# A change to a kernel

A Trainium2 kernel in raw Bass. Each change is traced through the code before it is run; then its result is given, and at the end why.

## The inputs

The reference program's inputs, by name, type and shape:

~~~text
x: float32 [3125, 256]
src: int32 [53125]
dst: int32 [53125]
L0_gnn_ln1_w: float32 [256]
L0_gnn_ln1_b: float32 [256]
L0_gnn_ln2_w: float32 [256]
L0_gnn_ln2_b: float32 [256]
L0_gnn_wq: float32 [256, 256]
L0_gnn_bq: float32 [256]
L0_gnn_wk: float32 [256, 256]
L0_gnn_bk: float32 [256]
L0_gnn_wv: float32 [256, 256]
L0_gnn_bv: float32 [256]
L0_gnn_wskip: float32 [256, 256]
L0_gnn_bskip: float32 [256]
L0_gnn_w1: float32 [256, 512]
L0_gnn_b1: float32 [512]
L0_gnn_w2: float32 [512, 256]
L0_gnn_b2: float32 [256]
L0_ffn_Wr: float32 [256, 8]
L0_ffn_br: float32 [8]
L0_ffn_W1: float32 [8, 256, 512]
L0_ffn_b1: float32 [8, 512]
L0_ffn_W2: float32 [8, 512, 256]
L0_ffn_b2: float32 [8, 256]
L0_ffn_gamma: float32 [256]
L0_ffn_beta: float32 [256]
L1_gnn_W1: float32 [256, 256]
L1_gnn_b1: float32 [256]
L1_gnn_W2: float32 [256, 256]
L1_gnn_b2: float32 [256]
L1_gnn_a: float32 [1]
L1_ffn_Wr: float32 [256, 8]
L1_ffn_br: float32 [8]
L1_ffn_ln_g: float32 [8, 256]
L1_ffn_ln_b: float32 [8, 256]
L1_ffn_W1: float32 [8, 256, 1024]
L1_ffn_b1: float32 [8, 1024]
L1_ffn_W2: float32 [8, 1024, 256]
L1_ffn_b2: float32 [8, 256]
~~~

## The kernel

This version passes the check below. Parts that the changes do not touch are left out, as marked.

~~~python
from contextlib import ExitStack
import math
import concourse.bass as bass
from concourse import mybir
F32 = mybir.dt.float32
F16 = mybir.dt.float16
BF16 = mybir.dt.bfloat16
I32 = mybir.dt.int32
ALU = mybir.AluOpType
ACT = mybir.ActivationFunctionType
AX = mybir.AxisListType.X
P = 128
N = 3125
D = 256
KD = D // P
E = 53125
HEADS = 4
C = D // HEADS
NT = (N + P - 1) // P
TAIL = N - (NT - 1) * P
EC = (E + P - 1) // P
RING = 8
ET = ((E + NT * (P - 1)) // P + RING) // RING * RING
EXPERTS = 8
EPS = 1e-5
FAR = 1e30
# ... lines 27 to 32 stand in the diff
def at(i, n=1):
    return bass.ds(i, n)
def flat(ap):
    return ap.rearrange("p o d -> p (o d)")
class Scope:
    def __init__(self, nc, ctx, tag):
        self.nc, self.ctx, self.tag = nc, ctx, tag
        self.sems = []
# ... lines 41 to 45 left out
    def sb(self, name, shape, dt=F32):
        return self.ctx.enter_context(self.nc.sbuf_tensor(f"{name}_{self.tag}", shape, dt))
    def ps(self, name, shape, dt=F32):
        return self.ctx.enter_context(self.nc.psum_tensor(f"{name}_{self.tag}", shape, dt))
    def sem(self, name):
        self.sems.append(self.nc.alloc_semaphore(f"{name}_{self.tag}"))
        return self.sems[-1]
def chained(dve, sem):
    step = [0]
    def then(ins):
        step[0] += 1
        ins.then_inc(sem, 1)
        dve.wait_ge(sem, step[0])
    return then
def row(dram, n=D):
    return dram.rearrange("(o d) -> o d", o=1).to_broadcast([P, n])
def constants(nc, sc):
# ... lines 63 to 65 left out
         "real": sc.sb("real", [P, P]), "ident": sc.sb("ident", [P, P]), "ident_b": sc.sb("ident_b", [P, P], BF16),
         "ones_b": sc.sb("ones_b", [P, P], BF16)}
    with ExitStack() as inner:
        filled = Scope(nc, inner, "const").sem("filled")
        block = inner.enter_context(nc.Block())
        @block.gpsimd
        def _(pool):
# ... lines 73 to 77 left out
            nc.gpsimd.memset(c["ones"][:, :], 1.0).then_inc(filled, 1)
# ... lines 79 to 87 left out
def load_nodes(nc, x, X):
    with ExitStack() as ctx:
        sc = Scope(nc, ctx, "load")
        cleared, loaded = sc.sem("cleared"), sc.sem("loaded")
        block = ctx.enter_context(nc.Block())
        @block.vector
        def _(dve):
            nc.vector.memset(X[:, NT - 1, :], 0.0).then_inc(cleared, 1)
        @block.sync
        def _(sp):
            sp.dma_start(X[:, 0:NT - 1, :], x[0:(NT - 1) * P, :].rearrange("(b p) d -> p b d", p=P)).then_inc(loaded, 16)
# ... lines 99 to 114 stand in the diff
        oth_i = sc.sb("oth_i", [P, EC], I32)
        tmp_i = sc.sb("tmp_i", [P, EC], I32)
        bucket_f = sc.sb("bucket_f", [P, EC])
        pay = sc.sb("pay", [P, 3, EC])
        member = sc.sb("member", [P, NT, EC])
        running = sc.sb("running", [P, NT, EC])
        zero = sc.sb("zero", [P, 1])
        count = sc.sb("count", [P, NT])
        upto = sc.sb("upto", [P, NT])
        ti = sc.sb("ti", [P, NT], I32)
        tf = sc.sb("tf", [P, NT])
        first = sc.sb("first", [P, NT])
        offset = sc.sb("offset", [P, NT])
        pos_f = sc.sb("pos_f", [P, EC])
        tile_f = sc.sb("tile_f", [P, EC])
        lane_f = sc.sb("lane_f", [P, EC])
        bfl = sc.sb("bfl", [1, ETX])
# ... lines 132 to 137 stand in the diff
        ps = [sc.ps(f"sorted{k}", [P, 512]) for k in range(3)]
        ps_before = sc.ps("before", [P, NT])
        ps_total = sc.ps("total", [P, NT])
# ... lines 141 to 146 stand in the diff
        def _(sp):
            sp.wait_ge(padded, 2)
            for dram, tile in ((key, key_i), (other, oth_i)):
# ... lines 150 to 155 stand in the diff
            nc.vector.memset(key_i[:, :], NT * P).then_inc(padded, 1)
            nc.vector.memset(oth_i[:, :], 0).then_inc(padded, 1)
            nc.vector.memset(zero[:, :], 0.0)
            nc.vector.memset(other_of[:, ET:ETX], 0)
            nc.vector.memset(local_of[:, ET:ETX], -1.0)
            nc.vector.memset(bucket_of[:, :], 0)
            nc.vector.memset(zl[:, :], 0.0)
            then(nc.vector.memset(zr[:, :], 0.0))
            dve.wait_ge(loaded, 64)
            then(nc.vector.tensor_scalar(tmp_i[:, :], key_i[:, :], 7, None, ALU.arith_shift_right))
# ... lines 166 to 179 left out
            nc.vector.tensor_tensor(count[:, 1:NT], upto[:, 1:NT], upto[:, 0:NT - 1], ALU.subtract).then_inc(counted, 1)
            dve.wait_ge(summed, 1)
# ... lines 182 to 201 left out
                then(nc.vector.tensor_tensor(begun, consts["iota_tf"][0:1, h * half:(h + 1) * half, None].to_broadcast([1, half, NT]),
                                             first[0:1, None, :].to_broadcast([1, half, NT]), ALU.is_ge))
                then(nc.vector.tensor_reduce(bfl[:, h * half:(h + 1) * half], begun, AX, ALU.add))
            then(nc.vector.tensor_scalar(bucket_of[:, LEAD:LEAD + ETX], bfl[:, :], -1.0, None, ALU.add))
            nc.vector.sem_inc(onehots_used, 2)
            with dve.Fori(0, EC // 2) as i:
                for u in range(2):
                    j = i * 2 + u
                    dve.wait_ge(onehots_used, j + 1)
                    nc.vector.tensor_scalar(in_tile[:, u, :], consts["iota_t"][:, :], tile_f[:, at(j)], None,
                                            ALU.is_equal).then_inc(onehots, 1)
                    for k in range(3):
                        nc.vector.tensor_scalar(in_lane[:, u, k, :], consts["iota_l"][:, :], lane_f[:, at(j)],
                                                pay[:, k, at(j)], ALU.is_equal, ALU.mult).then_inc(onehots, 1)
# ... lines 216 to 223 left out
            nc.tensor.matmul(ps_before[:, :], consts["below"][:, :], count[:, :], start=True, stop=True)
            nc.tensor.matmul(ps_total[:, :], consts["ones"][:, :], count[:, :], start=True, stop=True).then_inc(summed, 1)
# ... lines 226 to 234 left out
def layer_norm(nc, tag, src, dst, gamma=None, beta=None, add_to=None):
    with ExitStack() as ctx:
        sc = Scope(nc, ctx, tag)
# ... lines 238 to 243 left out
        loaded, chain, deviated = sc.sem("loaded"), sc.sem("chain"), sc.sem("deviated")
        stats_done, aggregated, scaled = sc.sem("stats_done"), sc.sem("aggregated"), sc.sem("scaled")
        block = ctx.enter_context(nc.Block())
        @block.sync
        def _(sp):
            if gamma is not None:
                sp.dma_start(g_row[:, :], row(gamma)).then_inc(loaded, 16)
                sp.dma_start(b_row[:, :], row(beta)).then_inc(loaded, 16)
        @block.scalar
        def _(act):
            act.wait_ge(aggregated, NT + 1)
            nc.scalar.activation(rstd[:, :], moments[:, :, 1], ACT.Sqrt, bias=eps[:, 0:1]).then_inc(deviated, 1)
# ... lines 256 to 284 left out
        sc = Scope(nc, ctx, tag)
        r = sc.sb("r", [P, D])
        loaded, chain = sc.sem("loaded"), sc.sem("chain")
        block = ctx.enter_context(nc.Block())
        @block.sync
        def _(sp):
            if row_dram is not None:
                sp.dma_start(r[:, :], row(row_dram)).then_inc(loaded, 16)
        @block.vector
        def _(dve):
            if row_dram is not None:
                dve.wait_ge(loaded, 16)
            work(r, chained(dve, chain))
# ... lines 298 to 302 left out
        sc = Scope(nc, ctx, tag)
# ... lines 304 to 307 left out
        ps_turn = [sc.ps(f"turn{u}", [P, D]) for u in range(2)]
        out = [sc.ps(f"out{u}", [P, max(width, 512) if width > 256 else width]) for u in range(2)]
        loaded, stored = sc.sem("loaded"), sc.sem("stored")
        pool_placed, pe_turned, act_turned = sc.sem("pool_placed"), sc.sem("pe_turned"), sc.sem("act_turned")
        pe_projected, dve_handled = sc.sem("pe_projected"), sc.sem("dve_handled")
        block = ctx.enter_context(nc.Block())
        @block.sync
        def _(sp):
            for dram, c0 in weights:
                sp.dma_start(W[:, :, c0:c0 + dram.shape[1]], dram.rearrange("(k p) n -> p k n", p=P)).then_inc(loaded, 16)
            for dram, c0 in bias_rows:
                sp.dma_start(biases[:, c0:c0 + dram.shape[0]], row(dram, dram.shape[0])).then_inc(loaded, 16)
            if stores:
                sp.wait_ge(dve_handled, (NT + 2) * steps)
                for table, buf in stores:
                    sp.dma_start(table.rearrange("(b p) d -> p b d", p=P), buf[:, :, :]).then_inc(stored, 16)
                sp.wait_ge(stored, 16 * len(stores))
        @block.gpsimd
        def _(pool):
            def body(t0, n):
                for u in range(n):
                    pool.wait_ge(pe_turned, t0 * 2 + (u + 1) * 2)
                    nc.gpsimd.tensor_copy(placed[:, u, :], flat(source[:, at(t0 + u), :])).then_inc(pool_placed, 1)
            in_pairs(pool, body)
# ... lines 332 to 354 left out
        def _(act):
            nc.scalar.sem_inc(act_turned, 2)
            def body(t0, n):
                for u in range(n):
                    act.wait_ge(pe_turned, t0 * 2 + (u + 3) * 2)
                    act.wait_ge(pe_projected, t0 + (u + 1))
                    nc.scalar.activation(turned[:, u, :], ps_turn[u][:, :], ACT.Copy).then_inc(act_turned, 1)
            in_pairs(act, body)
# ... lines 363 to 369 left out
                    def then(ins):
                        made[0] += 1
                        ins.then_inc(dve_handled, 1)
# ... lines 373 to 378 left out
        sc = Scope(nc, ctx, tag)
        placed = sc.sb("placed", [P, 2, D])
        ps_turn = [sc.ps(f"turn{u}", [P, D]) for u in range(2)]
        pool_placed, pe_turned, act_turned = sc.sem("pool_placed"), sc.sem("pe_turned"), sc.sem("act_turned")
        block = ctx.enter_context(nc.Block())
        @block.gpsimd
        def _(pool):
            def body(t0, n):
                for u in range(n):
                    pool.wait_ge(pe_turned, t0 * 2 + (u + 1) * 2)
                    nc.gpsimd.tensor_copy(placed[:, u, :], flat(source[:, at(t0 + u), :])).then_inc(pool_placed, 1)
            in_pairs(pool, body)
        @block.tensor
        def _(pe):
            nc.tensor.sem_inc(pe_turned, 4)
            def body(t0, n):
                for u in range(n):
                    pe.wait_ge(pool_placed, t0 + (u + 1))
                    pe.wait_ge(act_turned, t0 + (u + 1))
                    for k in range(KD):
                        nc.tensor.transpose(ps_turn[u][:, k * P:(k + 1) * P], placed[:, u, k * P:(k + 1) * P],
                                            consts["ident"][:, :]).then_inc(pe_turned, 1)
            in_pairs(pe, body)
        @block.scalar
        def _(act):
            nc.scalar.sem_inc(act_turned, 2)
            def body(t0, n):
                for u in range(n):
                    act.wait_ge(pe_turned, t0 * 2 + (u + 3) * 2)
                    nc.scalar.activation(dest[:, :, at((t0 + u) * P, P)], ps_turn[u][:, :].rearrange("p (k n) -> p k n", k=KD),
                                         ACT.Copy).then_inc(act_turned, 1)
            in_pairs(act, body)
# ... lines 411 to 414 left out
SLOTS = 4
LEAD = 4
# ... lines 417 to 422 left out
def done(eng, sem, i, s, lag=0):
# ... lines 424 to 435 left out
    shape = [P, n, P]
# ... lines 437 to 439 left out
    local_of, other_of, bucket_of = edges
    with ExitStack() as ctx:
        sc = Scope(nc, ctx, "score")
        rows = sc.sb("rows", [P, RING, D])
# ... lines 444 to 451 left out
        ps_turn = [sc.ps(f"turn{u}", [P, STEP * P]) for u in range(2)]
        ps_q = [sc.ps(f"q{u}", [P, STEP * D]) for u in range(2)]
        ps_all = [sc.ps(f"all{u}", [P, STEP, HEADS * P]) for u in range(2)]
        gathered = [sc.sem(f"gathered{r}") for r in range(RING)]
        indexed, begun, cleared = sc.sem("indexed"), sc.sem("begun"), sc.sem("cleared")
        dve_onehot, pe_turned, act_turned, act_away = (sc.sem(s) for s in ("dve_onehot", "pe_turned", "act_turned", "act_away"))
# ... lines 458 to 460 left out
        block = ctx.enter_context(nc.Block())
        @block.gpsimd
        def _(pool):
            gather_rows(nc, pool, k_table, rows, index, indexed, begun, gathered)
# ... lines 465 to 470 left out
            def turn(i, s):
                u, v = s % 2, s % SLOTS
                done(act, pe_turned, i, s)
                done(act, pe_q, i, s, SLOTS)
                nc.scalar.activation(turned[:, v, :, :].rearrange("p g e -> p (g e)"), ps_turn[u][:, :],
                                     ACT.Copy).then_inc(act_turned, 1)
                done(act, pe_all, i, s, SLOTS)
                nc.scalar.activation(away[:, v, :, :].rearrange("p g e -> p (g e)"), ps_turn[u][:, :], ACT.Copy, bias=-FAR,
                                     scale=FAR).then_inc(act_away, 1)
# ... lines 480 to 493 left out
            def turn(i, s):
                u = s % 2
                done(pe, dve_onehot, i, s)
                done(pe, act_away, i, s, 2)
                for g in range(STEP):
                    tr = nc.tensor.transpose(ps_turn[u][:, g * P:(g + 1) * P], onehot[:, u, g, :], consts["ident"][:, :])
                tr.then_inc(pe_turned, 1)
# ... lines 501 to 609 left out
    local_of, other_of, bucket_of = edges
    with ExitStack() as ctx:
        sc = Scope(nc, ctx, "attend")
        rows = sc.sb("rows", [P, RING, D])
# ... lines 614 to 618 left out
        ps_turn = [sc.ps(f"turn{u}", [P, BANK]) for u in range(2)]
        ps_most = [sc.ps(f"most{u}", [P, BANK]) for u in range(2)]
        ps_sum = [[sc.ps(f"sum{u}{g}", [P, BANK]) for g in range(STEP)] for u in range(2)]
        gathered = [sc.sem(f"gathered{r}") for r in range(RING)]
        indexed, begun, cleared, each_added = sc.sem("indexed"), sc.sem("begun"), sc.sem("cleared"), sc.sem("each_added")
        dve_onehot, pe_turned, act_turned, pe_most = (sc.sem(s) for s in ("dve_onehot", "pe_turned", "act_turned", "pe_most"))
        dve_less, act_exp, dve_message, pe_summed = (sc.sem(s) for s in ("dve_less", "act_exp", "dve_message", "pe_summed"))
        block = ctx.enter_context(nc.Block())
        @block.gpsimd
        def _(pool):
            gather_rows(nc, pool, v_table, rows, index, indexed, begun, gathered)
# ... lines 630 to 635 left out
            def turn(i, s):
                u = s % 2
                done(act, pe_turned, i, s)
                done(act, pe_most, i, s, 2)
                nc.scalar.activation(turned[:, u, :, :].rearrange("p g e -> p (g e)"), ps_turn[u][:, 0:STEP * P],
                                     ACT.Copy).then_inc(act_turned, 1)
# ... lines 642 to 660 left out
            def turn(i, s):
                u = s % 2
                done(pe, dve_onehot, i, s)
                done(pe, act_turned, i, s, 2)
                for g in range(STEP):
                    tr = nc.tensor.transpose(ps_turn[u][:, g * P:(g + 1) * P], onehot[:, s % SLOTS, g, :],
                                             consts["ident"][:, :])
                tr.then_inc(pe_turned, 1)
# ... lines 669 to 749 left out
    cur = flat(total[:, at(buckets[LEAD + s * STEP + g]), 0:width])
# ... lines 751 to 753 left out
    local_of, other_of, bucket_of = edges
    with ExitStack() as ctx:
        sc = Scope(nc, ctx, tag)
        rows = sc.sb("rows", [P, RING, D + 1])
# ... lines 758 to 760 left out
        gathered = [sc.sem(f"gathered{r}") for r in range(RING)]
        indexed, begun, cleared, each_added = sc.sem("indexed"), sc.sem("begun"), sc.sem("cleared"), sc.sem("each_added")
        dve_onehot, pe_summed = sc.sem("dve_onehot"), sc.sem("pe_summed")
        block = ctx.enter_context(nc.Block())
        @block.gpsimd
        def _(pool):
            gather_rows(nc, pool, table, rows, index, indexed, begun, gathered)
        @block.scalar
        def _(act):
            for s in range(STEPS):
                copy_index(nc, index, other_of, s * STEP, s, indexed)
            with act.Fori(0, ET // RING) as i:
                for s in range(STEPS):
                    done(act, pe_summed, i, s)
                    copy_index(nc, index, other_of, i * RING + (s * STEP + RING), s, indexed)
# ... lines 776 to 809 left out
        sc = Scope(nc, ctx, "join")
        none = sc.sb("none", [P, NT, HEADS])
        chain = sc.sem("chain")
        block = ctx.enter_context(nc.Block())
# ... lines 814 to 825 left out
def divide_by_count(nc, tag, total, table=None, bias=None, slope=None, residual=None, dest=None, add_to=None):
    with ExitStack() as ctx:
        sc = Scope(nc, ctx, tag)
# ... lines 829 to 833 left out
        loaded, chain, divided, stored = sc.sem("loaded"), sc.sem("chain"), sc.sem("divided"), sc.sem("stored")
        block = ctx.enter_context(nc.Block())
        @block.sync
        def _(sp):
            if table is not None:
                sp.wait_ge(divided, 1)
                sp.dma_start(table.rearrange("(b p) d -> p b d", p=P), total[:, :, 0:D]).then_inc(stored, 16)
                sp.wait_ge(stored, 16)
            else:
                sp.dma_start(b_row[:, :], row(bias)).then_inc(loaded, 16)
                sp.dma_start(a[:, :], row(slope, 1)).then_inc(loaded, 16)
# ... lines 845 to 870 left out
    found = []
# ... lines 872 to 874 left out
        first = sc[f"first{n}"]
        one = sc[f"one{n}"]
        wide = [P, T, EXPERTS]
# ... lines 878 to 896 left out
def softmax_steps(nc, dve, then, peak, sums, x, T, exp_asked, exp_done, n):
    shape = [P, T, x.shape[2]]
    then(nc.vector.tensor_reduce(peak[:, :], x[:, :, :], AX, ALU.max))
    nc.vector.tensor_tensor(x[:, :, :], x[:, :, :], peak[:, :, None].to_broadcast(shape), ALU.subtract).then_inc(exp_asked, 1)
# ... lines 901 to 904 left out
def route_all(nc, consts, U, Wr, br, chosen, gate):
    capacity = float(math.ceil(N * 1.25 / EXPERTS))
    with ExitStack() as ctx:
        sc = Scope(nc, ctx, "route")
        wr = sc.sb("wr", [P, D, EXPERTS])
        wide = sc.sb("wide", [P, D, EXPERTS])
# ... lines 911 to 916 left out
        peak, sums = sc.sb("peak", [P, 1]), sc.sb("sums", [P, 1])
        tops = top_buffers(sc, 1)
        total = sc.ps("total", [P, D])
        loaded, chain, summed = sc.sem("loaded"), sc.sem("chain"), sc.sem("summed")
        exp_asked, exp_done = sc.sem("exp_asked"), sc.sem("exp_done")
        block = ctx.enter_context(nc.Block())
        @block.sync
        def _(sp):
            sp.dma_start(wr[:, :, :].rearrange("p d e -> p (d e)"), row(Wr.rearrange("d e -> (d e)"), D * EXPERTS)).then_inc(loaded, 16)
            sp.dma_start(br_row[:, 0, :], row(br, EXPERTS)).then_inc(loaded, 16)
        @block.tensor
        def _(pe):
            nc.tensor.matmul(total[:, :], consts["real"][:, :], U[:, NT - 1, :], start=True, stop=False)
            for t in range(NT - 1):
                mm = nc.tensor.matmul(total[:, :], consts["ones"][:, :], U[:, t, :], start=False, stop=(t == NT - 2))
            mm.then_inc(summed, 1)
        @block.scalar
        def _(act):
            for n, x in enumerate((rw, rw, two)):
                act.wait_ge(exp_asked, n + 1)
                nc.scalar.activation(x[:, :, :], x[:, :, :], ACT.Exp).then_inc(exp_done, 1)
        @block.vector
        def _(dve):
            then = chained(dve, chain)
            dve.wait_ge(loaded, 32)
            dve.wait_ge(summed, 1)
# ... lines 943 to 946 left out
            softmax_steps(nc, dve, then, peak, sums, rw, 1, exp_asked, exp_done, 1)
            then(nc.vector.tensor_scalar(load[:, :, :], rw[:, :, :], float(N), None, ALU.mult))
            then(nc.vector.tensor_scalar(over[:, :, :], load[:, :, :], capacity, None, ALU.max))
            then(nc.vector.reciprocal(over[:, :, :], over[:, :, :]))
            then(nc.vector.scalar_tensor_tensor(out=rw[:, :, :], in0=over[:, :, :], scalar=capacity, in1=rw[:, :, :],
                                                op0=ALU.mult, op1=ALU.mult))
            softmax_steps(nc, dve, then, peak, sums, rw, 1, exp_asked, exp_done, 2)
            found = top_two(nc, tops, then, consts, rw, 1)
            for n, (best, first, one) in enumerate(found):
                then(nc.vector.tensor_copy(two[:, 0, n:n + 1], best[:, :]))
# ... lines 957 to 969 stand in the diff
        def _(sp):
            sp.dma_start(br_row[:, :], row(br, EXPERTS)).then_inc(loaded, 16)
        @block.scalar
# ... lines 973 to 991 stand in the diff
    slots = min(2, experts)
    half = GW // 2
    with ExitStack() as ctx:
        sc = Scope(nc, ctx, tag)
        w1 = [sc.sb(f"w1_{s}", [P, KD, F]) for s in range(slots)]
        w2 = [sc.sb(f"w2_{s}", [P, J, D]) for s in range(slots)]
        b1c = [sc.sb(f"b1_{s}", [P, J]) for s in range(slots)]
        b2r = [sc.sb(f"b2_{s}", [P, D]) for s in range(slots)]
        gc = [sc.sb(f"gc_{s}", [P, KD]) for s in range(slots)]
        bc = [sc.sb(f"bc_{s}", [P, KD]) for s in range(slots)]
        xe = sc.sb("xe", [P, KD, GW])
        hid = sc.sb("hid", [P, J, GW])
        part = sc.sb("part", [P, 2, D])
        ps_h = [sc.ps(f"h{u}", [P, 2, 512]) for u in range(2)]
        ps_y = [sc.ps(f"y{u}", [P, D]) for u in range(2)]
        loaded = [sc.sem(f"loaded{s}") for s in range(slots)]
        weights_used, pool_x, pe_h, act_h = (sc.sem(s) for s in ("weights_used", "pool_x", "pe_h", "act_h"))
        pe_y, dve_part, dve_acc = (sc.sem(s) for s in ("pe_y", "dve_part", "dve_acc"))
        loads = 4 + (2 if affine else 0)
        xs = KD * (2 if affine else 1)
        started = sc.sem("started")
        block = ctx.enter_context(nc.Block())
        def each(eng, body, before=None, after=None):
# ... lines 1015 to 1028 left out
        def _(sp):
            def load(s, ep):
# ... lines 1031 to 1033 left out
                sp.wait_ge(weights_used, e + 1) if chosen is None else None
# ... lines 1035 to 1041 left out
                for tile, dram in lot:
                    sp.dma_start(tile, dram, allow_slow_non_contiguous=True).then_inc(loaded[s], 16)
# ... lines 1044 to 1051 left out
        def _(pool):
            def body(s, e, g, step):
# ... lines 1054 to 1057 left out
                if affine:
                    pool.wait_ge(pool_x, step * xs + KD)
                    nc.gpsimd.sem_inc(started, 1)
                    for k in range(KD):
                        nc.gpsimd.tensor_scalar(xe[:, k, :], xe[:, k, :], gc[s][:, k:k + 1], bc[s][:, k:k + 1], ALU.mult,
                                                ALU.add).then_inc(pool_x, 1)
            def before(s, ep):
                pool.wait_ge(loaded[s], ep * (16 * loads) + 16 * loads)
                nc.gpsimd.sem_inc(started, 1)
            each(pool, body, before)
        @block.tensor
        def _(pe):
            nc.tensor.sem_inc(pe_h, 2)
            def before(s, ep):
                pe.wait_ge(loaded[s], ep * (16 * loads) + 16 * loads)
                nc.tensor.sem_inc(started, 1)
            def body(s, e, g, step):
                pe.wait_ge(pool_x, step * xs + xs)
                for j in range(J):
                    pe.wait_ge(act_h, step * J + (j + 1))
# ... lines 1078 to 1081 left out
                    mm.then_inc(pe_h, 1)
                pe.wait_ge(act_h, step * J + (J + 2))
                for v in range(GT):
                    pe.wait_ge(dve_part, step * GT + (v + 1 if v == 0 else v))
                    for j in range(J):
                        mm = nc.tensor.matmul(ps_y[v % 2][:, :], hid[:, j, v * P:(v + 1) * P], w2[s][:, j, :],
                                              start=(j == 0), stop=(j == J - 1))
                    mm.then_inc(pe_y, 1)
            each(pe, body, before)
        @block.scalar
        def _(act):
            nc.scalar.sem_inc(act_h, 2)
            def before(s, ep):
                act.wait_ge(loaded[s], ep * (16 * loads) + 16 * loads)
                nc.scalar.sem_inc(started, 1)
            def body(s, e, g, step):
                for j in range(J):
                    act.wait_ge(pe_h, step * J + (j + 3))
                    nc.scalar.activation(hid[:, j, :].rearrange("p (a n) -> p a n", a=2), ps_h[j % 2][:, :, 0:half], ACT.Gelu,
                                         bias=b1c[s][:, j:j + 1]).then_inc(act_h, 1)
            each(act, body, before)
        @block.vector
        def _(dve):
            nc.vector.sem_inc(dve_part, 1)
            nc.vector.sem_inc(dve_acc, 2)
            nc.vector.sem_inc(weights_used, slots)
            def before(s, ep):
                dve.wait_ge(loaded[s], ep * (16 * loads) + 16 * loads)
                nc.vector.sem_inc(started, 1)
            def body(s, e, g, step):
                for v in range(GT):
                    dve.wait_ge(pe_y, step * GT + (v + 1))
                    dve.wait_ge(dve_acc, step * GT + (v + 2))
                    nc.vector.tensor_tensor(part[:, v % 2, :], ps_y[v % 2][:, :], b2r[s][:, :], ALU.add).then_inc(dve_part, 1)
                    dve.wait_ge(dve_part, step * GT + (v + 2))
                    cur = flat(acc[:, at(g * GT + v), :])
                    nc.vector.scalar_tensor_tensor(out=cur, in0=part[:, v % 2, :], scalar=gate(g * GT + v, e, s), in1=cur,
                                                   op0=ALU.mult, op1=ALU.add).then_inc(dve_acc, 1)
            def after(s, ep):
                dve.wait_ge(dve_acc, (ep * slots + (s + 1)) * (GROUPS * GT) + 2)
                nc.vector.sem_inc(weights_used, 1)
            each(dve, body, before, after)
def program(nc, x, src, dst, ln1_w, ln1_b, ln2_w, ln2_b, wq, bq, wk, bk, wv, bv, wskip, bskip, w1, b1, w2, b2,
# ... lines 1125 to 1130 stand in the diff
        def edge_lists(name):
# ... lines 1132 to 1138 stand in the diff
        load_nodes(nc, x, X)
        layer_norm(nc, "ln_x0", X, U)
        with ExitStack() as part:
            loc = Scope(nc, part, "att")
            Q3 = loc.sb("Q3", [P, NT, 3 * D], BF16)
            with ExitStack() as inner:
                kv = Scope(nc, inner, "kv")
                H, K, V = kv.sb("H", [P, NT, D]), kv.sb("K", [P, NT, D]), kv.sb("V", [P, NT, D])
                layer_norm(nc, "ln_1", U, H, ln1_w, ln1_b)
                q, rest = kv.sb("q", [P, 2, D]), kv.sb("rest", [P, 2, D])
                def handle(u, t, ps, biases, then, settle):
# ... lines 1150 to 1153 left out
                    cur = flat(U[:, at(t), :])
# ... lines 1155 to 1177 left out
            total = loc.sb("total", [P, NT, AW])
# ... lines 1179 to 1182 left out
        with ExitStack() as part:
            loc = Scope(nc, part, "ff1")
            H, uT = loc.sb("H", [P, NT, D]), loc.sb("uT", [P, KD, NT * P])
# ... lines 1186 to 1188 left out
        with ExitStack() as part:
            loc = Scope(nc, part, "ff2")
            uT = loc.sb("uT", [P, KD, NT * P])
            chosen, gate = loc.sb("chosen", [1, 2], I32), loc.sb("gate", [P, 2])
# ... lines 1193 to 1197 left out
        with ExitStack() as part:
            loc = Scope(nc, part, "hyper")
            H, total = loc.sb("H", [P, NT, D]), loc.sb("total", [P, NT, AW])
            layer_norm(nc, "ln_x2", X, U)
            def handle(u, t, ps, biases, then, settle):
                then(nc.vector.tensor_copy(flat(H[:, at(t), :]), ps[:, :]))
            project(nc, "conv_1", c, U, [(hW1, 0)], [], D, 1, handle, [(tables[2], H)])
            edge_sums(nc, "to_dst_1", c, tables[2], by_dst, total)
            divide_by_count(nc, "mean_1", total, table=tables[3])
            edge_sums(nc, "to_src_1", c, tables[3], by_src, total)
            divide_by_count(nc, "act_1", total, bias=hb1, slope=slope, dest=H)
            project(nc, "conv_2", c, H, [(hW2, 0)], [], D, 1, handle, [(tables[4], H)])
            edge_sums(nc, "to_dst_2", c, tables[4], by_dst, total)
            divide_by_count(nc, "mean_2", total, table=tables[5])
            edge_sums(nc, "to_src_2", c, tables[5], by_src, total)
# ... lines 1213 to 1232 stand in the diff
        "L0_ffn_gamma", "L0_ffn_beta", "L1_gnn_W1", "L1_gnn_b1", "L1_gnn_W2", "L1_gnn_b2", "L1_gnn_a", "L1_ffn_Wr",
        "L1_ffn_br", "L1_ffn_ln_g", "L1_ffn_ln_b", "L1_ffn_W1", "L1_ffn_b1", "L1_ffn_W2", "L1_ffn_b2"]
def kernel(**inputs):
    import numpy as _np
    import concourse.bacc as _bacc
    from concourse import mybir as _mybir
    from concourse.bass_utils import run_bass_kernel_spmd as _run
    nc = _bacc.Bacc("TRN2", target_bir_lowering=False, num_devices=1)
# ... lines 1241 to 1249 left out
~~~

## The check

Each version is built for the chip and then run in the instruction-level simulator with its race detector on. The run must end, and the outputs must be finite and agree with the reference within bounds. A version can fail by a data race, a semaphore race, a deadlock, NaN or inf, wrong values, a read of memory that it has not written, or a refusal by the build. The simulator fills memory that was never written with NaN and refuses most reads of bytes that still belong to an earlier tile.

## Change 1, to the kernel above

~~~diff
--- before.py
+++ after.py
@@ -27,6 +27,9 @@
 GT = 5
 GROUPS = NT // GT
 GW = GT * P
+BT = 256
+BATCHES = (2 * N + EXPERTS * (BT - 1)) // BT
+WSLOTS = 4
 ETX = ET + RING
 BANK = 512
 AW = D + HEADS
@@ -99,16 +102,7 @@
             sp.wait_ge(cleared, 1)
             sp.dma_start(X[0:TAIL, NT - 1, :], x[(NT - 1) * P:N, :]).then_inc(loaded, 16)
             sp.wait_ge(loaded, 32)
-def store_nodes(nc, X, out):
-    with ExitStack() as ctx:
-        stored = Scope(nc, ctx, "store").sem("stored")
-        block = ctx.enter_context(nc.Block())
-        @block.sync
-        def _(sp):
-            sp.dma_start(out[0:(NT - 1) * P, :].rearrange("(b p) d -> p b d", p=P), X[:, 0:NT - 1, :]).then_inc(stored, 16)
-            sp.dma_start(out[(NT - 1) * P:N, :], X[0:TAIL, NT - 1, :]).then_inc(stored, 16)
-            sp.wait_ge(stored, 32)
-def sort_edges(nc, tag, key, other, consts, local_of, other_of, bucket_of):
+def sort_edges(nc, tag, key, other, consts, local_of, other_of, bucket_of, cleared=None):
     with ExitStack() as ctx:
         sc = Scope(nc, ctx, tag)
         key_i = sc.sb("key_i", [P, EC], I32)
@@ -132,6 +126,7 @@
         in_tile = sc.sb("in_tile", [P, 2, ET], F16)
         in_lane = sc.sb("in_lane", [P, 2, 3, P], F16)
         zl = sc.sb("zl", [P, P], F16)
+        zeros = sc.sb("zeros", [P, 8 * D])
         zr = sc.sb("zr", [P, ET], F16)
         merged = sc.sb("merged", [P, ET])
         begun = running[0:1, :, :].rearrange("p b j -> p (b j)")[:, 0:NT * (ETX // 2)].rearrange("p (t b) -> p t b", b=NT)
@@ -141,6 +136,7 @@
         loaded, padded, chain = sc.sem("loaded"), sc.sem("padded"), sc.sem("chain")
         counted, summed = sc.sem("counted"), sc.sem("summed")
         onehots, onehots_used = sc.sem("onehots"), sc.sem("onehots_used")
+        zeros_made, zeroed = sc.sem("zeros_made"), sc.sem("zeroed")
         full = E // EC
         block = ctx.enter_context(nc.Block())
         @block.sync
@@ -150,6 +146,17 @@
                 sp.dma_start(tile[0:full, :], dram[0:full * EC].rearrange("(p j) -> p j", j=EC)).then_inc(loaded, 16)
                 sp.dma_start(tile[full:full + 1, 0:E - full * EC],
                              dram[full * EC:E].rearrange("(p j) -> p j", p=1)).then_inc(loaded, 16)
+            if cleared is not None:
+                sp.wait_ge(zeros_made, 1)
+                pieces = BATCHES * BT // (8 * P)
+                table = cleared[0:BATCHES * BT, :].rearrange("(n p r) d -> n p (r d)", p=P, r=8)
+                for n in range(pieces):
+                    sp.dma_start(table[n, :, :], zeros[:, :]).then_inc(zeroed, 16)
+                sp.wait_ge(zeroed, 16 * pieces)
+        @block.gpsimd
+        def _(pool):
+            if cleared is not None:
+                nc.gpsimd.memset(zeros[:, :], 0.0).then_inc(zeros_made, 1)
         @block.vector
         def _(dve):
             then = chained(dve, chain)
@@ -957,13 +964,23 @@
                 then(nc.vector.tensor_scalar(chosen[:, n:n + 1], first[0:1, :], float(EXPERTS), None, ALU.add))
             softmax_steps(nc, dve, then, peak, sums, two, 1, exp_asked, exp_done, 3)
             then(nc.vector.tensor_copy(gate[:, :], two[:, 0, :]))
-def route_each(nc, consts, logits, br, gate):
+def route_each(nc, consts, logits, br, gate, put, get, expert_of):
     with ExitStack() as ctx:
         sc = Scope(nc, ctx, "each")
         br_row = sc.sb("br_row", [P, EXPERTS])
         peak, sums = sc.sb("peak", [P, NT]), sc.sb("sums", [P, NT])
         tops = top_buffers(sc, NT)
+        member = sc.sb("member", [P, EXPERTS, NT])
+        running = sc.sb("running", [P, EXPERTS, NT])
+        zero = sc.sb("zero", [P, 1])
+        upto, count = sc.sb("upto", [P, EXPERTS]), sc.sb("count", [P, EXPERTS])
+        batches_i, batches = sc.sb("batches_i", [P, EXPERTS], I32), sc.sb("batches", [P, EXPERTS])
+        first, offset = sc.sb("first", [P, EXPERTS]), sc.sb("offset", [P, EXPERTS])
+        place, missing = sc.sb("place", [P, NT]), sc.sb("missing", [P, NT])
+        begun, begun_sum = sc.sb("begun", [1, BATCHES, EXPERTS]), sc.sb("begun_sum", [1, BATCHES])
+        ps_before, ps_total = sc.ps("before", [P, BANK]), sc.ps("total", [P, BANK])
         loaded, chain, exp_asked, exp_done = sc.sem("loaded"), sc.sem("chain"), sc.sem("exp_asked"), sc.sem("exp_done")
+        counted, summed = sc.sem("counted"), sc.sem("summed")
         block = ctx.enter_context(nc.Block())
         wide = [P, NT, EXPERTS]
         @block.sync
@@ -973,19 +990,232 @@
         def _(act):
             act.wait_ge(exp_asked, 1)
             nc.scalar.activation(logits[:, :, :], logits[:, :, :], ACT.Exp).then_inc(exp_done, 1)
+        @block.tensor
+        def _(pe):
+            pe.wait_ge(counted, 1)
+            nc.tensor.matmul(ps_before[:, 0:EXPERTS], consts["below"][:, :], count[:, :], start=True, stop=True)
+            nc.tensor.matmul(ps_total[:, 0:EXPERTS], consts["ones"][:, :], count[:, :], start=True,
+                             stop=True).then_inc(summed, 1)
         @block.vector
         def _(dve):
             then = chained(dve, chain)
+            nc.vector.memset(zero[:, :], 0.0)
             dve.wait_ge(loaded, 16)
             then(nc.vector.tensor_tensor(logits[:, :, :], logits[:, :, :], br_row[:, None, :].to_broadcast(wide), ALU.add))
             softmax_steps(nc, dve, then, peak, sums, logits, NT, exp_asked, exp_done, 1)
-            (p1, _, one1), (p2, _, one2) = top_two(nc, tops, then, consts, logits, NT)
-            then(nc.vector.tensor_tensor(sums[:, :], p1[:, :], p2[:, :], ALU.add))
+            found = top_two(nc, tops, then, consts, logits, NT)
+            then(nc.vector.tensor_tensor(sums[:, :], found[0][0][:, :], found[1][0][:, :], ALU.add))
             then(nc.vector.reciprocal(sums[:, :], sums[:, :]))
-            for p, one in ((p1, one1), (p2, one2)):
-                then(nc.vector.tensor_tensor(p[:, :], p[:, :], sums[:, :], ALU.mult))
-                then(nc.vector.tensor_tensor(one[:, :, :], one[:, :, :], p[:, :, None].to_broadcast(wide), ALU.mult))
-            then(nc.vector.tensor_tensor(gate[:, :, :], one1[:, :, :], one2[:, :, :], ALU.add))
+            for k, (prob, _, one) in enumerate(found):
+                nc.vector.tensor_tensor(gate[:, :, k], prob[:, :], sums[:, :], ALU.mult)
+                last = one[:, NT - 1, :]
+                then(nc.vector.tensor_tensor(last, last, consts["real"][:, 0:EXPERTS], ALU.mult))
+            ones = [one[:, :, :].rearrange("p t e -> p e t") for _, _, one in found]
+            then(nc.vector.tensor_tensor(member[:, :, :], ones[0], ones[1], ALU.add))
+            then(nc.vector.tensor_tensor_scan(running[:, :, :].rearrange("p e t -> p (e t)"),
+                                              member[:, :, :].rearrange("p e t -> p (e t)"),
+                                              zero[:, 0:1].to_broadcast([P, EXPERTS * NT]), 0.0, ALU.add, ALU.add))
+            then(nc.vector.tensor_copy(upto[:, :], running[:, :, NT - 1]))
+            then(nc.vector.tensor_copy(count[:, 0:1], upto[:, 0:1]))
+            nc.vector.tensor_tensor(count[:, 1:], upto[:, 1:], upto[:, 0:EXPERTS - 1], ALU.subtract).then_inc(counted, 1)
+            dve.wait_ge(summed, 1)
+            then(nc.vector.tensor_scalar(batches_i[:, :], ps_total[:, 0:EXPERTS], float(BT - 1), None, ALU.add))
+            then(nc.vector.tensor_scalar(batches_i[:, :], batches_i[:, :], BT.bit_length() - 1, None, ALU.arith_shift_right))
+            then(nc.vector.tensor_copy(batches[:, :], batches_i[:, :]))
+            then(nc.vector.tensor_tensor_scan(first[:, :], batches[:, :], zero[:, 0:1].to_broadcast([P, EXPERTS]), 0.0,
+                                              ALU.add, ALU.add))
+            then(nc.vector.tensor_tensor(first[:, :], first[:, :], batches[:, :], ALU.subtract))
+            then(nc.vector.scalar_tensor_tensor(out=offset[:, :], in0=first[:, :], scalar=float(BT),
+                                                in1=ps_before[:, 0:EXPERTS], op0=ALU.mult, op1=ALU.add))
+            then(nc.vector.tensor_tensor(offset[:, 1:], offset[:, 1:], upto[:, 0:EXPERTS - 1], ALU.subtract))
+            then(nc.vector.tensor_tensor(running[:, :, :], running[:, :, :],
+                                         offset[:, :, None].to_broadcast([P, EXPERTS, NT]), ALU.add))
+            for k in range(2):
+                then(nc.vector.tensor_tensor(member[:, :, :], running[:, :, :], ones[k], ALU.mult))
+                then(nc.vector.tensor_reduce(place[:, :], member[:, :, :].rearrange("p e t -> p t e"), AX, ALU.add))
+                then(nc.vector.tensor_scalar(missing[:, :], place[:, :], 0.0, float(BATCHES * BT + 1), ALU.is_equal, ALU.mult))
+                then(nc.vector.tensor_tensor(missing[:, :], missing[:, :], place[:, :], ALU.add))
+                then(nc.vector.tensor_scalar(put[:, :, k], missing[:, :], -1.0, None, ALU.add))
+                then(nc.vector.tensor_scalar(get[:, :, k], place[:, :], -1.0, 0.0, ALU.add, ALU.max))
+            then(nc.vector.tensor_tensor(begun[:, :, :],
+                                         consts["iota_tf"][0:1, 0:BATCHES, None].to_broadcast([1, BATCHES, EXPERTS]),
+                                         first[0:1, None, :].to_broadcast([1, BATCHES, EXPERTS]), ALU.is_ge))
+            then(nc.vector.tensor_reduce(begun_sum[:, :], begun[:, :, :], AX, ALU.add))
+            then(nc.vector.tensor_scalar(expert_of[:, :], begun_sum[:, :], -1.0, None, ALU.add))
+def run_experts(nc, consts, U, put, expert_of, params, affine, batch_in, batch_out):
+    W1, b1, W2, b2 = params
+    F = W1.shape[2]
+    J = F // P
+    V = BT // P
+    with ExitStack() as ctx:
+        sc = Scope(nc, ctx, "experts")
+        slots = range(WSLOTS)
+        w1 = [sc.sb(f"w1_{s}", [P, KD, F]) for s in slots]
+        w2 = [sc.sb(f"w2_{s}", [P, J, D]) for s in slots]
+        b1c = [sc.sb(f"b1c{s}", [P, J]) for s in slots]
+        b2r = [sc.sb(f"b2r{s}", [P, D]) for s in slots]
+        gc = [sc.sb(f"gc{s}", [P, KD]) for s in slots]
+        bc = [sc.sb(f"bc{s}", [P, KD]) for s in slots]
+        x = [sc.sb(f"x{s}", [P, V, D]) for s in slots]
+        y = [sc.sb(f"y{s}", [P, V, D]) for s in slots]
+        xe = sc.sb("xe", [P, 2, KD, BT])
+        hid = sc.sb("hid", [P, J, BT])
+        ps_turn = [sc.ps(f"turn{u}", [P, KD * BT]) for u in range(2)]
+        ps_h = [sc.ps(f"h{u}", [P, BANK]) for u in range(2)]
+        ps_y = [sc.ps(f"y{u}", [P, BANK]) for u in range(2)]
+        loads = 6
+        loaded = [sc.sem(f"loaded{s}") for s in slots]
+        x_loaded = [sc.sem(f"x_loaded{s}") for s in slots]
+        stored = [sc.sem(f"stored{s}") for s in slots]
+        scattered = sc.sem("scattered")
+        pe_turned, dve_xe, pe_h, act_h, pe_y, dve_y = (sc.sem(n) for n in (
+            "pe_turned", "dve_xe", "pe_h", "act_h", "pe_y", "dve_y"))
+        block = ctx.enter_context(nc.Block())
+        rounds = BATCHES // WSLOTS
+        def each(eng, body):
+            for s in slots:
+                body(0, s, True, False)
+            with eng.Fori(1, rounds - 1) as i:
+                for s in slots:
+                    body(i, s, False, False)
+            for s in slots:
+                body(rounds - 1, s, False, s == WSLOTS - 1)
+        def rows_of(table, n):
+            return table[at(n * BT, BT), :].rearrange("(v p) d -> p v d", p=P)
+        @block.sync
+        def _(sp):
+            def load_weights(i, s):
+                e = sp.value_load(expert_of[0:1, at(i * WSLOTS + s)], min_val=0, max_val=EXPERTS - 1)
+                for tile, dram in ((w1[s][:, :, :], W1[at(e), :, :].rearrange("o (k p) f -> p (o k) f", p=P)),
+                                   (w2[s][:, :, :], W2[at(e), :, :].rearrange("o (j p) d -> p (o j) d", p=P)),
+                                   (b1c[s][:, :], b1[at(e), :].rearrange("o (j p) -> p (o j)", p=P)),
+                                   (b2r[s][:, :], b2[at(e), :].to_broadcast([P, D])),
+                                   (gc[s][:, :], affine[0][at(e), :].rearrange("o (k p) -> p (o k)", p=P)),
+                                   (bc[s][:, :], affine[1][at(e), :].rearrange("o (k p) -> p (o k)", p=P))):
+                    sp.dma_start(tile, dram, allow_slow_non_contiguous=True).then_inc(loaded[s], 16)
+            for s in slots:
+                load_weights(0, s)
+            sp.wait_ge(scattered, 16 * 2 * NT)
+            for s in slots:
+                sp.dma_start(x[s][:, :, :], rows_of(batch_in, s)).then_inc(x_loaded[s], 16)
+            with sp.Fori(1, rounds) as i:
+                for s in slots:
+                    sp.wait_ge(dve_y, i * (WSLOTS * V) + ((s + 1 - WSLOTS) * V + V))
+                    load_weights(i, s)
+                    sp.dma_start(x[s][:, :, :], rows_of(batch_in, i * WSLOTS + s)).then_inc(x_loaded[s], 16)
+        @block.gpsimd
+        def _(pool):
+            for t in range(NT):
+                for k in range(2):
+                    pool.indirect_dma_start(batch_in, bass.IndirectOffsetOnAxis(ap=put[:, t, k:k + 1], axis=0),
+                                            U[:, t, :], None).then_inc(scattered, 16)
+            def body(i, s, first, last):
+                n = i * WSLOTS + s
+                pool.wait_ge(dve_y, i * (WSLOTS * V) + ((s + 1) * V + V))
+                pool.dma_start(rows_of(batch_out, n), y[s][:, :, :]).then_inc(stored[s], 16)
+            each(pool, body)
+            for s in slots:
+                pool.wait_ge(stored[s], 16 * rounds)
+        @block.tensor
+        def _(pe):
+            def turn(i, s):
+                u = s % 2
+                pe.wait_ge(x_loaded[s], i * 16 + 16)
+                pe.wait_ge(dve_xe, i * (WSLOTS * KD) + (s + 1) * KD)
+                for k in range(KD):
+                    for v in range(V):
+                        tr = nc.tensor.transpose(ps_turn[u][:, k * BT + v * P:k * BT + (v + 1) * P],
+                                                 x[s][:, v, k * P:(k + 1) * P], consts["ident"][:, :])
+                tr.then_inc(pe_turned, 1)
+            def body(i, s, first, last):
+                u = s % 2
+                pe.wait_ge(loaded[s], i * (16 * loads) + 16 * loads)
+                pe.wait_ge(dve_xe, i * (WSLOTS * KD) + (s + 3) * KD)
+                for j in range(J):
+                    pe.wait_ge(act_h, i * (WSLOTS * J) + (s * J + j + 1))
+                    for k in range(KD):
+                        mm = nc.tensor.matmul(ps_h[j % 2][:, 0:BT], w1[s][:, k, j * P:(j + 1) * P], xe[:, u, k, :],
+                                              start=(k == 0), stop=(k == KD - 1))
+                    mm.then_inc(pe_h, 1)
+                if s < WSLOTS - 1:
+                    turn(i, s + 1)
+                elif not last:
+                    turn(i + 1, 0)
+                pe.wait_ge(act_h, i * (WSLOTS * J) + ((s + 1) * J + 2))
+                for v in range(V):
+                    pe.wait_ge(dve_y, i * (WSLOTS * V) + (s * V + v + 1))
+                    for j in range(J):
+                        mm = nc.tensor.matmul(ps_y[v][:, 0:D], hid[:, j, v * P:(v + 1) * P], w2[s][:, j, :],
+                                              start=(j == 0), stop=(j == J - 1))
+                    mm.then_inc(pe_y, 1)
+            turn(0, 0)
+            each(pe, body)
+        @block.scalar
+        def _(act):
+            nc.scalar.sem_inc(act_h, 2)
+            def body(i, s, first, last):
+                act.wait_ge(loaded[s], i * (16 * loads) + 16 * loads)
+                for j in range(J):
+                    act.wait_ge(pe_h, i * (WSLOTS * J) + (s * J + j + 1))
+                    nc.scalar.activation(hid[:, j, :], ps_h[j % 2][:, 0:BT], ACT.Gelu, bias=b1c[s][:, j:j + 1]).then_inc(act_h, 1)
+            each(act, body)
+        @block.vector
+        def _(dve):
+            nc.vector.sem_inc(dve_xe, 2 * KD)
+            nc.vector.sem_inc(dve_y, V)
+            def scale_shift(i, s):
+                dve.wait_ge(loaded[s], i * (16 * loads) + 16 * loads)
+                dve.wait_ge(pe_turned, i * WSLOTS + (s + 1))
+                for k in range(KD):
+                    nc.vector.tensor_scalar(xe[:, s % 2, k, :], ps_turn[s % 2][:, k * BT:(k + 1) * BT], gc[s][:, k:k + 1],
+                                            bc[s][:, k:k + 1], ALU.mult, ALU.add).then_inc(dve_xe, 1)
+            def body(i, s, first, last):
+                if s < WSLOTS - 1:
+                    scale_shift(i, s + 1)
+                elif not last:
+                    scale_shift(i + 1, 0)
+                if not first:
+                    dve.wait_ge(stored[s], i * 16)
+                for v in range(V):
+                    dve.wait_ge(pe_y, i * (WSLOTS * V) + (s * V + v + 1))
+                    nc.vector.tensor_tensor(y[s][:, v, :], ps_y[v][:, 0:D], b2r[s][:, :], ALU.add).then_inc(dve_y, 1)
+            scale_shift(0, 0)
+            each(dve, body)
+def join_experts(nc, batch_out, get, gate, X, out):
+    with ExitStack() as ctx:
+        sc = Scope(nc, ctx, "join_experts")
+        rows = sc.sb("rows", [P, NT, 2, D])
+        gathered = [sc.sem(f"gathered{g}") for g in range(GROUPS)]
+        chain, joined, stored = sc.sem("chain"), sc.sem("joined"), sc.sem("stored")
+        block = ctx.enter_context(nc.Block())
+        @block.gpsimd
+        def _(pool):
+            for t in range(NT):
+                for k in range(2):
+                    pool.indirect_dma_start(rows[:, t, k, :], None, batch_out,
+                                            bass.IndirectOffsetOnAxis(ap=get[:, t, k:k + 1], axis=0)).then_inc(
+                                                gathered[t // GT], 16)
+        @block.vector
+        def _(dve):
+            then = chained(dve, chain)
+            for g in range(GROUPS):
+                dve.wait_ge(gathered[g], 16 * 2 * GT)
+                lot = rows[:, g * GT:(g + 1) * GT, :, :]
+                cur = X[:, g * GT:(g + 1) * GT, :]
+                then(nc.vector.tensor_tensor(lot, lot, gate[:, g * GT:(g + 1) * GT, :, None].to_broadcast([P, GT, 2, D]),
+                                             ALU.mult))
+                then(nc.vector.tensor_tensor(cur, cur, lot[:, :, 0, :], ALU.add))
+                nc.vector.tensor_tensor(cur, cur, lot[:, :, 1, :], ALU.add).then_inc(joined, 1)
+        @block.sync
+        def _(sp):
+            for g in range(GROUPS):
+                sp.wait_ge(joined, g + 1)
+                full = GT if g < GROUPS - 1 else GT - 1
+                b0 = g * GT
+                sp.dma_start(out[b0 * P:(b0 + full) * P, :].rearrange("(b p) d -> p b d", p=P),
+                             X[:, b0:b0 + full, :]).then_inc(stored, 16)
+            sp.dma_start(out[(NT - 1) * P:N, :], X[0:TAIL, NT - 1, :]).then_inc(stored, 16)
+            sp.wait_ge(stored, 16 * (GROUPS + 1))
 def feed_forward(nc, tag, uT, acc, F, experts, params, gate, chosen=None, affine=None):
     W1, b1, W2, b2 = params
     J = F // P
@@ -1125,6 +1355,8 @@
             fWr, fbr, fW1, fb1, fW2, fb2, gamma, beta, hW1, hb1, hW2, hb2, slope,
             mWr, mbr, ln_g, ln_b, mW1, mb1, mW2, mb2, out):
     tables = [nc.dram_tensor(f"table{n}", (NT * P, D), F32, kind="Internal").ap() for n in range(6)]
+    batch_in = nc.dram_tensor("batch_in", (BATCHES * BT + 1, D), F32, kind="Internal").ap()
+    batch_out = nc.dram_tensor("batch_out", (BATCHES * BT, D), F32, kind="Internal").ap()
     with ExitStack() as ctx:
         keep = Scope(nc, ctx, "keep")
         c = constants(nc, keep)
@@ -1132,7 +1364,7 @@
             return (keep.sb(f"{name}_local", [P, ETX]), keep.sb(f"{name}_other", [P, ETX], I32),
                     keep.sb(f"{name}_bucket", [1, LEAD + ETX + LEAD], I32))
         by_dst, by_src = edge_lists("dst"), edge_lists("src")
-        sort_edges(nc, "sort_dst", dst, src, c, by_dst[0], by_dst[1], by_dst[2])
+        sort_edges(nc, "sort_dst", dst, src, c, by_dst[0], by_dst[1], by_dst[2], cleared=batch_in)
         sort_edges(nc, "sort_src", src, dst, c, by_src[0], by_src[1], by_src[2])
         X = keep.sb("X", [P, NT, D])
         U = keep.sb("U", [P, NT, D])
@@ -1213,20 +1445,18 @@
             divide_by_count(nc, "act_2", total, bias=hb2, slope=slope, residual=U, add_to=X)
         with ExitStack() as part:
             loc = Scope(nc, part, "moe")
-            uT = loc.sb("uT", [P, KD, NT * P])
-            gate = loc.sb("gate", [P, NT, EXPERTS])
+            gate = loc.sb("gate", [P, NT, 2])
             logits = loc.sb("logits", [P, NT, EXPERTS])
+            put, get = loc.sb("put", [P, NT, 2], I32), loc.sb("get", [P, NT, 2], I32)
+            expert_of = loc.sb("expert_of", [1, BATCHES], I32)
             layer_norm(nc, "ln_x3", X, U)
             def handle(u, t, ps, biases, then, settle):
                 then(nc.vector.tensor_copy(flat(logits[:, at(t), :]), ps[:, :]))
             project(nc, "logits", c, U, [(mWr, 0)], [], EXPERTS, 1, handle, [])
-            route_each(nc, c, logits, mbr, gate)
+            route_each(nc, c, logits, mbr, gate, put, get, expert_of)
             layer_norm(nc, "ln_4", U, U)
-            turn_nodes(nc, "turn_3", c, U, uT)
-            gates = gate[:, :, :].rearrange("p t e -> p (t e)")
-            feed_forward(nc, "ffn_3", uT, X, 4 * D, EXPERTS, (mW1, mb1, mW2, mb2),
-                         lambda t, e, s: gates[:, at(t * EXPERTS + e)], affine=(ln_g, ln_b))
-        store_nodes(nc, X, out)
+            run_experts(nc, c, U, put, expert_of, (mW1, mb1, mW2, mb2), (ln_g, ln_b), batch_in, batch_out)
+            join_experts(nc, batch_out, get, gate, X, out)
 _INS = ["x", "src", "dst", "L0_gnn_ln1_w", "L0_gnn_ln1_b", "L0_gnn_ln2_w", "L0_gnn_ln2_b", "L0_gnn_wq", "L0_gnn_bq",
         "L0_gnn_wk", "L0_gnn_bk", "L0_gnn_wv", "L0_gnn_bv", "L0_gnn_wskip", "L0_gnn_bskip", "L0_gnn_w1", "L0_gnn_b1",
         "L0_gnn_w2", "L0_gnn_b2", "L0_ffn_Wr", "L0_ffn_br", "L0_ffn_W1", "L0_ffn_b1", "L0_ffn_W2", "L0_ffn_b2",
~~~

### Trace

1. Hunks in order.
- Constants: BT=256, BATCHES=(6250+8·255)//256=32, WSLOTS=4.
- `store_nodes` goes. `sort_edges` gains `cleared`, buffer `zeros` (8 KiB a partition), semaphores `zeros_made` and `zeroed`, eight DMAs on sync and a gpsimd memset.
- `route_each` gains counting buffers, PSUM `before` and `total`, semaphores `counted` and `summed`, and outputs `put`, `get`, `expert_of`.
- `run_experts` (six PSUM tiles, four weight slots) and `join_experts` are new.
- `program` adds DRAM `batch_in` (8193 rows) and `batch_out` (8192 rows), and replaces the `moe` part.

2. Zeroing. `pieces`=8192//1024=8, and `table[n]` is [128, 2048], the shape of `zeros`. The gpsimd memset increments `zeros_made`, sync waits for 1, then issues eight DMAs on disjoint rows and waits for 128. Rows 0..8191 are finite before any scatter. Row 8192 is not zeroed; `rows_of` reads at most row 31·256+255=8191, so it is never read. The second sort passes no `cleared`, and its waits disappear along with its increments. Space in the sort, from the printed tiles, is roughly 116 KiB beside the constants and edge lists, which leaves room.

3. Routing, the masks. `gate[:, :, k]` has no `then`, but nothing in this block reads it. The next instruction multiplies `one[:, NT-1, :]` by `real`, whose use in `route_all` as the stationary operand for the last tile fits a 0/1 row mask. `then` waits for that one. Rows 53..127 of tile 24 get all-zero one-hots. How `top_two` forms `one` is left out; the removed code used it as a one-hot scaled by the probability.

4. Routing, the positions. The scan runs over (e,t), 200 elements. `upto` is the running count at the end of each expert, and `count` its difference. `count[:, 0:1]` is waited for before the instruction that increments `counted`, so PE sees all of `count`. PE's second matmul increments `summed`; matmuls complete in order, so `ps_before` is ready too.

Say expert 0 has 700 rows: 700+255=955, and 955>>8=3 batches. `first` is exclusive, so expert 1 starts at batch 3. `running + first·256 + before − upto[e−1]` is a 1-based row. `offset` reads one PSUM operand only, which suits the Vector engine. `place` is 0 for a masked row only; then `put`=0+8193−1=8192 and `get`=max(−1,0)=0. All values lie far below 2^24.

The batch total is at most floor(8290/256)=32. `expert_of` counts experts with first ≤ b, minus 1: 0..7 throughout, since first[0]=0, and unused batches take expert 7, which is harmless.

5. Scatter. Does anything collide? Live rows get unique positions, so the 50 scatters write distinct rows, except that the 75 masked partitions of t=24 all name row 8192, in both the k=0 and the k=1 DMA. Nothing orders these two; the Trainium skill says DMAs on one queue are not ordered, and that of duplicate indices in one DMA one writer's data remains. The value in that row is never read, so results cannot change. Whether the detector resolves the rows of an indirect destination is not shown. This stays a possible B.

6. Do the loads see the scatters? Sync waits `scattered` ≥ 16·2·25=800, the full total, before reading `batch_in`. U is written by `ln_4` in an earlier block.

7. Sync's slot reuse. In round i, slot s, it waits for `dve_y` ≥ 8i+2(s−3)+2. At i=1, s=0 this is 4: initial 2 plus both adds of batch 0. Those adds follow `pe_y`, which follows the batch's matmuls, its transposes and (through `act_h`) its Gelus. Hence w1, w2, b1c, b2r, gc, bc and x of the slot are free. `loaded[s]` gets 96 a round and is awaited at 96(i+1), all that has been issued; `x_loaded` likewise at 16(i+1).

8. PE against DVE, with n=4i+s. `dve_xe` starts at 4.
- turn(n) waits for 2n+2, so scale_shift(n−2) is done: `ps_turn[u]` is free.
- Body n waits for 2n+6, so scale_shift(n) is done.
- scale_shift(n+1) waits for `pe_turned` ≥ n+2, and that turn is issued after body n's first-layer matmuls, so the other `xe` half, last read in body n−1, is free.

n=0: turn(0) passes at 4≥2; DVE scales to 6; body 0 needs 6 and proceeds. n=31: `last` is true only for s=3 of round 7, on both engines, so no turn(32) is issued or awaited. `each` covers rounds 0, 1..6 and 7; sync covers 0 and 1..7.

9. PE against ACT. `act_h` starts at 2; matmul m=8n+j needs m+1, hence Gelu m−2 done, and J=8 keeps the `j%2` parity. Gelu into `hid` waits for `pe_h` of batch n, after the previous batch's y matmuls in PE order. The y matmuls need 8(n+1)+2: all Gelus done. For `ps_y[v]`, `dve_y` ≥ 2n+v+1 means the previous add of v is done. No engine pair shares a bank unordered.

10. Deadlock? At body (i,3), turn(i+1,0) needs x slot 0 reloaded, gated by batch (i,0)'s adds, already three batches back. DVE's scale_shift needs the same loads. DVE rewrites y[s] after `stored[s]` ≥ 16i, and pool stores after `dve_y` ≥ 2n+4. All advance.

11. Space. Run_experts holds w1 32 KiB, w2 32, b2r 4, x 8, y 8, xe 4, hid 8: about 96 KiB with X and U at 50. PSUM uses six of eight banks. One oddity: `sc.sb(f"y{s}")` and `sc.ps(f"y{u}")` both form "y0_experts", one in SBUF, one in PSUM. No printed line rejects a repeated name.

12. Join. Each group awaits 160 = ten gathers on its own semaphore. `batch_out` is fully stored: pool waits for 128 on each of four slots. `lot` and the gate broadcast are (5,2,256), three free dimensions. Two chained instructions precede the one that increments `joined`. Stores: groups 0–3 write five blocks, group 4 writes blocks 20..23, the tail 53 rows; 16·6=96 is awaited, replacing `store_nodes`.

13. Forecast. Counts, slots and values close. Two doubts stay open: the unordered writes to dump row 8192 and the repeated name. Neither changes a value, and no printed line turns either into a refusal. The riskiest new access is the slot reload, closed by `sp.wait_ge(dve_y, i * (WSLOTS * V) + ((s + 1 - WSLOTS) * V + V))`. A pass is expected, with B next and H after it.

Verdict before the run: it passes the check (chance of passing: 62 in 100).

### Result

The version was refused by the build.

~~~text
ValueError: Tensor name 'y0_experts' already used (TensorDebugInfo(tensor_name='y0_experts', format='NHC', shape=VecI64([128, 2, 256])))
  line 1477, in kernel: program(nc, *args)
  line 1458, in program: run_experts(nc, c, U, put, expert_of, (mW1, mb1, mW2, mb2), (ln_g, ln_b), batch_in, batch_out)
  line 1065, in run_experts: ps_y = [sc.ps(f"y{u}", [P, BANK]) for u in range(2)]
  line 52, in ps: return self.ctx.enter_context(self.nc.psum_tensor(f"{name}_{self.tag}", shape, dt))
~~~

## Trying a fix

Step 11 found it: `sc.sb(f"y{s}")` and `sc.ps(f"y{u}")` both form `y0_experts`, and the SBUF tile of shape [128, 2, 256] holds it first. Here the names must be distinct across both memories. Renaming the PSUM pair frees y0 and y1; no other printed name in `run_experts` or `join_experts` repeats.

~~~diff
--- before.py
+++ after.py
@@ -1063,5 +1063,5 @@
         ps_turn = [sc.ps(f"turn{u}", [P, KD * BT]) for u in range(2)]
         ps_h = [sc.ps(f"h{u}", [P, BANK]) for u in range(2)]
-        ps_y = [sc.ps(f"y{u}", [P, BANK]) for u in range(2)]
+        ps_y = [sc.ps(f"ps_y{u}", [P, BANK]) for u in range(2)]
         loads = 6
         loaded = [sc.sem(f"loaded{s}") for s in slots]
~~~

The names `ps_y0_experts` and `ps_y1_experts` occur nowhere else, and the patch changes no size, access or semaphore; PSUM stays at six of eight banks. What the refusal may have hidden is the rest of the new code: above all the 50 unordered scatters into `batch_in`, whose masked rows all name row 8192, and the dynamic weight loads. The semaphore counts close on recounting, so a pass is more likely than not. Chance of passing: 66 in 100.

The patched version failed with a data race.

~~~text
RaceCondition: Single-core race (core 0)
WRITE(batch_in) without proper synchronization with prior op WRITE(batch_in) that updates scattered_experts to 784, but this WRITE only waited on scattered_experts >= 0 since its last clear or decrement (1354 increments before that are not counted). Both are SDMA packets (numbered per (queue, engine) ring, over the whole run, in the order their producers registered them): prior is packets on SWDGE queue 0 (qPoolDynamic) engines 5,6,7,8,9,10,11,12,13,14,15 (#2688 on engine 0); current is packets on SWDGE queue 0 (qPoolDynamic) engines 5,6,7,8,9,10,11,12,13,14,15 (#2689 on engine 0): the two DMA [cut]
[cut]
~~~

### A second try, on top of the first

The first fault is gone; a second one that it hid shows. `scattered` reaches 784 = 16·49 with the scatter t=24, k=0, so the current write is the fiftieth, t=24, k=1. The message is cut after that pair. `real` clears both one-hots of partitions 53..127 in the last tile, so `place` is 0 and `put` is 8192 for either k: 75 partitions write row 8192 in each DMA, with no wait between the two. Queue order does not order writes. Step 5 saw this and left it open because the row is never read. The line `indirect_dma_start(batch_in, ...)` over all partitions sets it off. A wait would still leave 75 equal indices inside one DMA; scattering only TAIL partitions of that tile removes both. Gathers repeat rows only as reads.

~~~diff
--- before.py
+++ after.py
@@ -1108,6 +1108,7 @@
             for t in range(NT):
                 for k in range(2):
-                    pool.indirect_dma_start(batch_in, bass.IndirectOffsetOnAxis(ap=put[:, t, k:k + 1], axis=0),
-                                            U[:, t, :], None).then_inc(scattered, 16)
+                    live = P if t < NT - 1 else TAIL
+                    pool.indirect_dma_start(batch_in, bass.IndirectOffsetOnAxis(ap=put[0:live, t, k:k + 1], axis=0),
+                                            U[0:live, t, :], None).then_inc(scattered, 16)
             def body(i, s, first, last):
                 n = i * WSLOTS + s
~~~

The last two scatters now cover partitions 0..52, whose positions are unique, so no row of `batch_in` is written twice after the zeroing. Each DMA still adds 16, so 50 scatters still give 800 for sync. The new risk is an indirect DMA over 53 partitions, a shape used nowhere else in print. The earlier 48 scatters raised no report, which supports row-level tracking; the expert loop and the join have not been reached yet as far as the message shows. Chance of passing: 76 in 100.

The patched version passed the check.

The check confirms both patches together: no name repeats, and no write lands on row 8192. Neither was run on a chip. The rename cures the refusal; `live` takes out the colliding writes and adds no waits. No live row is given up; row 8192 is now unused. The lines that fill `consts["real"]` and those that form the one-hots in `top_two` are left out, so that the masked partitions get `put` 8192 is inferred from how both are used; the race on the last two scatters, and its absence once partitions 53..127 are dropped, agree with it. A wait between the last two scatters is another place, which leaves equal indices within each.

## Why change 1 failed

As `Scope` calls `nc.sbuf_tensor` and `nc.psum_tensor` here, a tensor name may be used once across SBUF and PSUM; the message shows this rule. Before the change, `feed_forward` used `y{u}` in PSUM alone.

Two DMA writes to one row are not ordered by being on one queue, since in a ring a later write is not ordered after an earlier write, and here no wait stood between them. The check counts that as a race though the row is never read. `batch_in` and its scatters are new.

On a chip. The build refuses this version, so no program exists and nothing reaches a chip.

The trace in hindsight. Step 11 went wrong. It found the exact pair, "both form "y0_experts", one in SBUF, one in PSUM", then let it go with "No printed line rejects a repeated name". It took the lack of a printed check as leave for the name to repeat. The printed code pointed the other way: `Scope` appends a tag to every name, and the other printed scopes keep their SBUF and PSUM names apart, as `hid` beside `h{u}` does in `feed_forward`. A collision of two identical strings deserved to rank first; step 13 dismissed it again ("no printed line turns either into a refusal").

Step 5 had the second fault in full: the two scatters of t=24, the shared row 8192 and "Nothing orders these two". Its argument that the row is never read holds for the values, but the check fails a version by a data race whatever is read. Once the name was mended, the detector reported that pair. Step 13 weighed it by the same argument ("Neither changes a value"), so its forecast of a pass had two found faults against it.

To carry over. When a change adds buffers through helpers that build names from a name and a scope tag, write out the formatted names of all SBUF and PSUM tensors of that scope together, since `nc.sbuf_tensor` and `nc.psum_tensor`, called as `Scope` calls them here, refuse a repeated name across the two memories. Count two unordered writes to one place as a data race even where the value is never read.
